# A change to a kernel

A Trainium2 kernel in Tile. Each change is traced through the code before it is run; then its result is given, and at the end why.

## The inputs

The reference program's inputs, by name, type and shape:

~~~text
L0_attn_u: float32 [2, 1024, 128]
L0_attn_W_in: float32 [772, 128]
L0_attn_conv_w: float32 [512, 4]
L0_attn_conv_b: float32 [512]
L0_attn_dt_bias: float32 [4]
L0_attn_A_log: float32 [4]
L0_attn_D: float32 [4]
L0_attn_norm_weight: float32 [256]
L0_attn_W_out: float32 [128, 256]
L0_ffn_w1: float32 [8, 128, 64]
L0_ffn_b1: float32 [8, 64]
L0_ffn_w2: float32 [8, 64, 128]
L0_ffn_b2: float32 [8, 128]
L0_ffn_centroids: float32 [8, 128]
L0_ffn_w_route: float32 [8, 128]
L1_attn_Wq: float32 [128, 128]
L1_attn_Wk: float32 [128, 128]
L1_attn_Wv: float32 [128, 128]
L1_attn_Wb: float32 [128]
L1_attn_ln_g: float32 [128]
L1_attn_ln_b: float32 [128]
L1_ffn_router_w: float32 [8, 128]
L1_ffn_experts_bias: float32 [8]
L1_ffn_w1: float32 [8, 128, 256]
L1_ffn_w3: float32 [8, 128, 256]
L1_ffn_w2: float32 [8, 256, 128]
L1_ffn_sw1: float32 [1, 128, 256]
L1_ffn_sw3: float32 [1, 128, 256]
L1_ffn_sw2: float32 [1, 256, 128]
L2_attn_ln_g: float32 [128]
L2_attn_ln_b: float32 [128]
L2_attn_w_qkv: float32 [128, 384]
L2_attn_b_qkv: float32 [384]
L2_attn_w_gate: float32 [128, 128]
L2_attn_b_gate: float32 [128]
L2_attn_w_proj: float32 [128, 128]
L2_attn_b_proj: float32 [128]
L2_ffn_norm1_w: float32 [128]
L2_ffn_Wq: float32 [128, 128]
L2_ffn_Wk: float32 [128, 32]
L2_ffn_Wv: float32 [128, 32]
L2_ffn_Wo: float32 [128, 128]
L2_ffn_norm2_w: float32 [128]
L2_ffn_router_w: float32 [128, 8]
L2_ffn_router_b: float32 [8]
L2_ffn_W1: float32 [8, 128, 512]
L2_ffn_b1: float32 [8, 512]
L2_ffn_W2: float32 [8, 128, 512]
L2_ffn_b2: float32 [8, 512]
L2_ffn_W3: float32 [8, 512, 128]
L2_ffn_b3: float32 [8, 128]
L3_attn_norm_w: float32 [128]
L3_attn_op_w: float32 [128, 128]
L3_attn_op_b: float32 [128]
L3_attn_f_in_w: float32 [514, 64]
L3_attn_f_conv_w: float32 [384, 4]
L3_attn_f_conv_b: float32 [384]
L3_attn_f_dt_bias: float32 [2]
L3_attn_f_A_log: float32 [2]
L3_attn_f_D: float32 [2]
L3_attn_f_gnorm_w: float32 [128]
L3_attn_f_outp_w: float32 [64, 128]
L3_attn_b_in_w: float32 [514, 64]
L3_attn_b_conv_w: float32 [384, 4]
L3_attn_b_conv_b: float32 [384]
L3_attn_b_dt_bias: float32 [2]
L3_attn_b_A_log: float32 [2]
L3_attn_b_D: float32 [2]
L3_attn_b_gnorm_w: float32 [128]
L3_attn_b_outp_w: float32 [64, 128]
L3_ffn_router_w: float32 [16, 128]
L3_ffn_router_bias: float32 [16]
L3_ffn_up_proj: float32 [16, 128, 64]
L3_ffn_gate_proj: float32 [16, 128, 64]
L3_ffn_down_proj: float32 [16, 64, 128]
L3_ffn_sh_gate: float32 [128, 128]
L3_ffn_sh_up: float32 [128, 128]
L3_ffn_sh_down: float32 [128, 128]
~~~

## The kernel

This version passes the check below. Parts that the changes do not touch are left out, as marked.

~~~python
from contextlib import ExitStack
from itertools import chain
import numpy as np
import concourse.bacc as bacc
import concourse.bass as bass
import concourse.tile as tile
from concourse import mybir
from concourse.bass_utils import run_bass_kernel_spmd
F32 = mybir.dt.float32
F32R = mybir.dt.float32r
I32 = mybir.dt.int32
AF = mybir.ActivationFunctionType
ALU = mybir.AluOpType
AX = mybir.AxisListType
PSUM = bass.MemoryType.PSUM
DRAM = bass.MemoryType.DRAM
P = 128
NB, SEQ = 2, 1024
T = NB * SEQ
NT = T // P
TPB = SEQ // P
G = 4
NG = NT // G
LATE = [b * NG // NB + n for n in range(NG // NB) for b in range(NB)]
# ... lines 25 to 29 left out
    def __init__(self):
        self.parts, self.at, self.n = [], {}, 0
    def add(self, name, a):
        a = np.asarray(a)
        rows, dims = a.shape[0], a.shape[1:]
        flat = np.zeros((P, int(np.prod(dims))), np.float32)
        flat[:rows] = a.reshape(rows, -1)
        self.at[name] = (rows, self.n, dims)
# ... lines 38 to 40 left out
        return np.ascontiguousarray(np.concatenate(self.parts, axis=1))
class View:
    def __init__(self, t, pack):
        self.t, self.at = t, pack.at
    def __getitem__(self, name):
        rows, off, dims = self.at[name]
# ... lines 47 to 99 left out
    copy = np.arange(32) // 8
# ... lines 101 to 113 left out
        same = row // (2 * b) == col // (2 * b)
# ... lines 115 to 154 left out
    wq = np.asarray(i["L2_ffn_Wq"]).reshape(P, 4, 4, 1, 8).transpose(0, 2, 1, 3, 4)
    k.add("wq", np.repeat(wq, 4, axis=3).reshape(P, 4, P))
    wk = np.asarray(i["L2_ffn_Wk"]).reshape(P, 4, 1, 8)
# ... lines 158 to 165 left out
    parts = [
        a("W1"),
        a("W2"),
        a("W3").reshape(8, 4, P, P).transpose(0, 2, 1, 3).reshape(8, P, 512),
        a("b1").reshape(8, 4, P).transpose(0, 2, 1),
        a("b2").reshape(8, 4, P).transpose(0, 2, 1),
        np.broadcast_to(a("b3")[:, None, :], (8, P, P)),
    ]
    return np.concatenate(parts, axis=2)
# ... lines 175 to 199 left out
    nw = np.asarray(i["L3_attn_norm_w"])
# ... lines 201 to 214 left out
class Kern:
    def __init__(self, tc, c):
        self.tc, self.nc, self.c = tc, tc.nc, c
        self.turn = 0
        self.table, self.users, self.ahead = None, [], None
    def phase(self, name):
        table = self.nc.scalar.preload_act_table_set(name)
        for op in self.users or [self.table] * (self.table is not None):
            self.behind(table, op)
        self.table, self.users = table, []
    def act(self, out, in_, func, **kw):
        op = self.nc.scalar.activation(out, in_, func, **kw)
        if self.table is not None:
            self.behind(op, self.table)
        self.users.append(op)
        return op
# ... lines 231 to 236 left out
        w, a = (pool.tile(shape, F32, name="nw" + n, tag="nw" + n + str(shape[-1]), bufs=2) for n in "wa")
        yield lambda: nc.vector.tensor_scalar(w, in_, 0.5 * mul, 0.5 * eps, ALU.mult, ALU.add)
        yield from self.newton_rounds(out, w, a)
    def newton_rounds(self, out, w, a):
        nc = self.nc
        yield lambda: nc.vector.tensor_scalar(out.bitcast(I32), w.bitcast(I32), -0.5, 1593268703.0, ALU.mult, ALU.add)
        for _ in range(3):
            yield lambda: nc.vector.tensor_mul(a, out, out)
            yield lambda: nc.vector.scalar_tensor_tensor(a, a, -1.0, w, ALU.mult, ALU.mult)
            yield lambda: nc.vector.scalar_tensor_tensor(out, a, 1.5, out, ALU.add, ALU.mult)
    def copy(self, out, in_):
        self.turn += 1
        if self.turn % 2:
            self.nc.scalar.copy(out, in_)
        else:
            self.nc.vector.tensor_copy(out, in_)
    def mm(self, out, lhsT, rhs, start=True, stop=True):
        op = self.nc.tensor.matmul(out, lhsT=lhsT, rhs=rhs, start=start, stop=stop)
        if self.ahead is not None:
            self.behind(op, self.ahead)
        self.latest = op
    def to_feature_major(self, ps, src, dst, g):
        pt = ps.tile([P, G, P], F32, name="tp", tag="ps")
        for j in range(G):
            self.nc.tensor.transpose(pt[:, j, :], src(g * G + j), self.c["ident"])
        self.copy(dst[:, g * G * P : (g + 1) * G * P], pt.rearrange("p a b -> p (a b)"))
    def rsqrt(self, out, in_, mul, eps):
        nc = self.nc
        nc.vector.tensor_scalar(out, in_, mul, eps, ALU.mult, ALU.add)
        self.act(out, out, AF.Sqrt)
        nc.vector.reciprocal(out, out)
    def powers(self, out, in_, mul, eps):
        self.nc.vector.tensor_scalar(out, in_, mul, eps, ALU.mult, ALU.add)
        self.act(out, out, AF.Ln)
# ... lines 271 to 278 stand in the diff
            nc.vector.bn_aggr(mv[:, j, :], st)
        if newton:
            self.newton(pool, rs, mv[:, :, 1], 1.0, eps)
        else:
            self.rsqrt(rs, mv[:, :, 1], 1.0, eps)
        return mv, rs
    def mean_squares(self, out, mv, rs):
        self.nc.vector.tensor_mul(out, mv[:, :, 1], rs)
        self.nc.vector.tensor_mul(out, out, rs)
    def normalise(self, pool, ps, x, xn, xT, xs=None, ms=None):
        for g in range(NG):
            mv, rs = self.moments(pool, lambda j: x[:, g * G + j, :], G, 1e-5, "ln")
            if ms is not None:
                self.mean_squares(ms[:, g * G : (g + 1) * G], mv, rs)
            for j in range(G):
                i = g * G + j
                self.nc.vector.tensor_scalar(xn[:, i, :], x[:, i, :], mv[:, j, 0:1], rs[:, j : j + 1], ALU.subtract, ALU.mult)
            if xs is not None:
                keep_rows(self, xs, xn, g)
            self.to_feature_major(ps, lambda i: xn[:, i, :], xT, g)
# ... lines 299 to 302 left out
        before, e, after = self.softplus_parts(pool, out, x, shape)
# ... lines 304 to 308 left out
    def softplus_parts(self, pool, out, x, shape):
# ... lines 310 to 312 left out
        before = [lambda: v.scalar_tensor_tensor(e, x, -1.0, x, ALU.mult, ALU.min)]
        after = [
            lambda: v.tensor_scalar_add(s, e, 2.0),
            lambda: v.reciprocal(s, s),
            lambda: v.tensor_mul(s, s, e),
            lambda: v.tensor_mul(s2, s, s),
            lambda: v.tensor_scalar_mul(q, s2, 1.0 / 17.0),
# ... lines 320 to 325 left out
    def top2(self, pool, lg, E, both=None):
        nc = self.nc
        n_tiles = lg.shape[1]
        big = [P, n_tiles, E]
# ... lines 330 to 349 left out
    def lead(self, pool, m1, m2, first):
        d = pool.tile([P, NT], F32, name="rd", tag="rd")
        self.behind(self.nc.vector.tensor_sub(d, m2, m1), first)
        return d
    def pair_softmax(self, pool, d):
        nc = self.nc
        w = pool.tile([P, NT], F32, name="rw", tag="rw")
        self.act(d, d, AF.Exp)
        nc.vector.tensor_scalar_add(w, d, 1.0)
        nc.vector.reciprocal(w, w)
        nc.vector.tensor_mul(d, d, w)
        return w, d
# ... lines 362 to 371 left out
        lg = pool.tile([P, NT, E], F32, name="lg", tag="lg")
# ... lines 373 to 376 left out
class StateSpace:
    def __init__(self, K, pool, ps, parts):
        self.K, self.pool, self.ps, self.parts = K, pool, ps, parts
        for k, m in enumerate(parts):
            m["state"], m["halo"], m["front"], m["decay"], m["key"] = {}, {}, {}, {}, k
    def steps(self, dt):
        K, pool, ps, parts = self.K, self.pool, self.ps, self.parts
# ... lines 384 to 390 left out
        flat = lambda a: a.rearrange("p a b -> p (a b)")
        for k, m in enumerate(parts):
            nc.vector.tensor_add(dtr[:, k], pdt[:, :, k * H : k * H + H], m["dt_bias"].unsqueeze(1).to_broadcast([P, NT, H]))
        every = lambda a: a.rearrange("p n a b -> p (n a b)")
# ... lines 395 to 409 left out
        K, pool, parts = self.K, self.pool, self.parts
# ... lines 411 to 418 left out
        K, v, parts = self.K, self.K.nc.vector, self.parts
        H, n = parts[0]["H"], len(parts)
        at = slice(b * TPB, (b + 1) * TPB)
        flat = lambda a: a[:, :, at, :].rearrange("p n a b -> p n (a b)")
        pdt = tmp.tile([P, TPB, n * H], F32, name="pdt", bufs=2)
        before = [lambda: v.tensor_mul(pdt, raw, scale.unsqueeze(2).to_broadcast([P, TPB, n * H]))]
        for k, m in enumerate(parts):
            before.append(lambda k=k, m=m: v.tensor_add(self.raw[:, k, at], pdt[:, :, k * H : k * H + H], m["dt_bias"].unsqueeze(1).to_broadcast([P, TPB, H])))
        first, e, after = K.softplus_parts(tmp, flat(self.dt), flat(self.raw), [P, n, TPB * H])
        for k, m in enumerate(parts):
            after.append(lambda k=k, m=m: v.scalar_tensor_tensor(self.dA[:, k, at], self.dt[:, k, at], -1.0, m["rate"].unsqueeze(1).to_broadcast([P, TPB, H]), ALU.mult, ALU.mult))
        return before + first, e, after
    def totals(self, b):
        K, parts, n = self.K, self.parts, len(self.parts)
        H = parts[0]["H"]
        at = slice(b * TPB, (b + 1) * TPB)
# ... lines 435 to 441 left out
    def stacked(self, units):
        K, ps = self.K, self.ps
        nc = K.nc
        W = G * P
# ... lines 446 to 471 left out
    def front(self, units, busy=False):
        nc, K, ps = self.K.nc, self.K, self.ps
        pool = nc.vector if busy else nc.gpsimd
        W = G * P
# ... lines 476 to 480 left out
            xr, xs, sz = tile("xr", [P, nx + 2, W + 3]), tile("xs", [P, nx + 2, W], 4), tile("sz", [P, nx, W], 4)
# ... lines 482 to 501 left out
        for (m, b, n), (_, xr, _, _, _) in zip(units, made):
# ... lines 503 to 516 left out
    def decay(self, m, b, n, home, bufs, busy=False):
        K, ps = self.K, self.ps
# ... lines 519 to 525 left out
        bank = lambda name, shape=[P, W]: ps.tile(shape, F32, name=name, tag="ps")
# ... lines 527 to 546 left out
    def unit(self, m, b, n, busy=False):
        K, ps = self.K, self.ps
# ... lines 549 to 554 left out
        four = [P, G, P]
        W = G * P
        tile = lambda name, shape, bufs=2: self.pool.tile(shape, F32, name="u" + name, tag="u" + name, bufs=bufs)
        bank = lambda name, shape=[P, W]: ps.tile(shape, F32, name=name, tag="ps")
# ... lines 559 to 563 left out
        each = lambda a, k: a[:, i0 : i0 + G, 2 * k : 2 * k + 2].unsqueeze(3).to_broadcast([P, G, 2, 64])
# ... lines 565 to 567 left out
                nc.tensor.transpose(pt[:, j, :], tl(xs[:, k, :], j), c["ident"])
            if k < nx:
                nc.vector.tensor_mul(heads(xdt[:, k]), heads(pt), each(m["dt"], k))
                pool.tensor_mul(heads(xst[:, k]), heads(xdt[:, k]), each(m["rest"], k))
# ... lines 572 to 631 left out
        po = bank("pyo", four)
# ... lines 633 to 638 left out
    live = list(parts)
    while live:
        live = [p for p in live if next(p, p) is not p]
def run(*parts):
    live = [iter(p) for p in parts]
    while live:
        for p in list(live):
            part = next(p, None)
            if part is None:
                live.remove(p)
            else:
                part()
def grp(a, g):
    return a[:, g * G : (g + 1) * G, :]
def layer0(K, x, xn, xT, w, e):
    nc, tc, c = K.nc, K.tc, K.c
    with ExitStack() as es:
        pa = es.enter_context(tc.tile_pool(name="a0", bufs=1))
        pf = es.enter_context(tc.tile_pool(name="f0", bufs=1))
        sa = es.enter_context(tc.tile_pool(name="sa0", bufs=5, space=PSUM))
        sf = es.enter_context(tc.tile_pool(name="sf0", bufs=3, space=PSUM))
        K.phase("sqrt_and_others")
        ms = pf.tile([P, NT], F32, name="ms")
# ... lines 662 to 687 left out
        space = StateSpace(K, pa, sa, [m])
# ... lines 689 to 697 left out
        big = [P, NT, 8]
        lg = pf.tile(big, F32, name="lg")
        nc.vector.tensor_mul(lg, pl[:, :, :8], rn.unsqueeze(2).to_broadcast(big))
        nc.vector.tensor_add(lg, lg, pl[:, :, 8:16])
        m1, m2, _ = K.top2(pf, lg, 8)
        keep = pf.tile(big, F32, name="keep")
# ... lines 704 to 719 left out
        high = pf.tile([32, P], F32R, name="b2h")
        nc.scalar.copy(high, e["b2"])
        nc.vector.scalar_tensor_tensor(b2, high.bitcast(F32), e["blow"], e["b2"], ALU.mult, ALU.add)
        acc = {}
        def experts(g):
# ... lines 725 to 731 left out
            for k in range(4):
                ph = sf.tile([P, 512], F32, name="ph", tag="ps")
                K.mm(ph, e["w1"][:, k * P : (k + 1) * P], xT[:, g * 512 : (g + 1) * 512])
                hT.append(pf.tile([P, 512], F32, name="hT", bufs=6))
# ... lines 736 to 739 left out
            po = sf.tile([P, G, P], F32, name="po", tag="ps")
# ... lines 741 to 746 left out
        for n in range(TPB // G):
            if n:
                K.phase("exp_and_others")
                together(*(space.decay(m, b, n, pa, 2) for b in range(NB)))
                K.phase("gelu_and_others")
            together(*(space.unit(m, b, n) for b in range(NB)))
            for g in LATE[n * NB : n * NB + NB]:
                experts(g)
        K.phase("silu_and_others")
        for g in LATE:
            K.act(acc[g], acc[g], AF.Silu)
# ... lines 758 to 778 stand in the diff
            for n in range(n0, min(n0 + 2, d.n)):
                d.load(loaded[n0][:, n - n0, :], n)
        def block(n0):
            if n0 == 0:
                load_rows(0)
# ... lines 784 to 786 left out
            pair = range(n0, min(n0 + 2, d.n))
# ... lines 788 to 795 left out
                nc.tensor.transpose(pt[:, r, :], xb[:, r, :], c["ident"])
# ... lines 797 to 799 left out
            put = sf.tile([P, 2, 2, P], F32, name="pub", tag="ps")[:, :m]
# ... lines 801 to 805 left out
            sg = pf.tile([P, 2, 2, P], F32, name="sgb", bufs=2)[:, :m]
            nc.scalar.activation(sg, pgt, AF.Silu)
            nc.vector.tensor_mul(hb, sg, put)
            po = sf.tile([P, 2, P], F32, name="pob", tag="ps")[:, :m, :]
            for r in range(m):
                for k in range(2):
                    K.mm(po[:, r, :], hb[:, r, k, :], tw[r][:, 512 + k * P : 512 + (k + 1) * P], k == 0, k == 1)
            yb = pf.tile([P, 2, P], F32, name="yb", bufs=4)[:, :m, :]
            K.copy(yb, po)
# ... lines 815 to 822 stand in the diff
        def shared(g):
            rhs = xT[:, g * 512 : (g + 1) * 512]
            hT = pe.tile([P, 2, 512], F32, name="hT")
            for k in range(2):
                pgt = sf.tile([P, 512], F32, name="pgt", tag="ps")
                put = sf.tile([P, 512], F32, name="put", tag="ps")
                K.mm(pgt, t13[:, 0, k * P : (k + 1) * P], rhs)
# ... lines 830 to 843 stand in the diff
            flat = lambda a: a.rearrange("p a b -> p (a b)")
            kr, vb, kb = tmp("kr"), tmp("vb"), tmp("kb")
            beta = pg.tile([P, G], F32, name="beta", bufs=2)
            kk = pg.tile([P, G], F32, name="kk", bufs=2)
            for j in range(G):
                i = g * G + j
                pk = sa.tile([P, 257], F32, name="pk", tag="ps")
# ... lines 851 to 865 left out
            pq = sa.tile([P, 512], F32, name="pq", tag="ps")
            K.mm(pq, w["wq"], xT[:, g * 512 : (g + 1) * 512])
            nc.scalar.mul(flat(grp(qT, g)), pq, float(P) ** -0.5)
            kT, kbT = tmp("kT"), tmp("kbT")
# ... lines 870 to 872 left out
                    nc.tensor.transpose(pt[:, j, :], src[:, j, :], c["ident"])
# ... lines 874 to 892 left out
                    nc.vector.tensor_sub(TTn, c["ident"].unsqueeze(1).to_broadcast(four), Lm)
                    pt = sa.tile(four, F32, name="pT0", tag="ps")
                    for j in range(G):
                        nc.tensor.transpose(pt[:, j, :], TTn[:, j, :], c["ident"])
# ... lines 897 to 954 left out
        def close(g):
            mv, rs = K.moments(pg, lambda j: o[:, g * G + j, :], G, 1e-5, "lo", True)
            for j in range(G):
                i = g * G + j
                nc.vector.tensor_scalar(o[:, i, :], o[:, i, :], mv[:, j, 0:1], rs[:, j : j + 1], ALU.subtract, ALU.mult)
            nc.gpsimd.tensor_mul(grp(o, g), grp(o, g), w["g"].unsqueeze(1).to_broadcast(four))
            nc.gpsimd.tensor_add(grp(o, g), grp(o, g), w["b"].unsqueeze(1).to_broadcast(four))
# ... lines 962 to 966 left out
        together(*(delta(g, b) for b, g in enumerate(LATE[NB:])))
        for g in LATE[:NB]:
            close(g)
        for t in range(G, TPB):
# ... lines 971 to 996 stand in the diff
                K.sumsq(keep, rs[:, i : i + 1], h[:, i, :])
            at = slice(gs[0] * G, gs[-1] * G + G)
            K.powers(rs[:, at], rs[:, at], 1.0 / P, 1e-6)
            for g in gs:
                normed[g] = keep.tile(four, F32, name="hn", bufs=2)
                for j in range(G):
                    i = g * G + j
                    nc.vector.scalar_tensor_tensor(normed[g][:, j, :], h[:, i, :], rs[:, i : i + 1], w["n2"], ALU.mult, ALU.mult)
                nc.sync.dma_start(inp["lists"][0].rearrange("(i p) d -> p i d", p=P)[:, g * G : (g + 1) * G, :], normed[g])
        def hidden_columns(g, ps, tag):
            pt = ps.tile(four, F32, name="tp", tag=tag)
# ... lines 1008 to 1034 stand in the diff
                    sc = e3.enter_context(tc.tile_pool(name="sc2", bufs=2, space=PSUM))
                    so = e3.enter_context(tc.tile_pool(name="so2", bufs=1, space=PSUM))
                    half = TPB * (TPB + 1) // 2
                    mid = TPB * (TPB + 1) - G * (G + 1) // 2
                    routed = [(half + 6, lambda: norm([0, 1])), (mid + 6, lambda: norm([3]))]
# ... lines 1040 to 1046 stand in the diff
            sa = e2.enter_context(tc.tile_pool(name="sa2", bufs=3, space=PSUM))
            sf = e2.enter_context(tc.tile_pool(name="sf2", bufs=5, space=PSUM))
            norm([2])
            K.table, K.users = None, []
            hidden_columns(2, sf, "ps")
            K.group_logits(sf, "ps", lg, hT, 2, w["wr"], w["br"], 8)
            with tc.tile_pool(name="r2", bufs=1) as pr:
                m1, m2, hot = K.top2(pr, lg, 8)
                d = Dispatch(K, pf, pr, sf, hot, 8, 2 * P, inp["lists"])
                w12 = K.pair_softmax(keep, K.lead(keep, m1, m2, d.last))
# ... lines 1057 to 1069 left out
                t = pf.tile([P, inp["rows"].shape[2]], F32, name="tw", bufs=3)
# ... lines 1071 to 1074 left out
                    nc.tensor.transpose(pt[:, r, :], xb[:, r, :], c["ident"])
# ... lines 1076 to 1080 left out
                    p2 = sf.tile([P, 2, 2 * P], F32, name="p2", tag="ps")
# ... lines 1082 to 1084 left out
                        sg = pf.tile([P, 2 * P], F32, name="sg", bufs=3)
                        nc.scalar.activation(sg, p1[:, k - k0, :], AF.Silu, bias=t[:, 1536 + k : 1537 + k])
                        nc.vector.scalar_tensor_tensor(hh[:, k, :], p2[:, k - k0, :], t[:, 1540 + k : 1541 + k], sg, ALU.add, ALU.mult)
                po = sf.tile([P, 2, P], F32, name="po", tag="ps")
# ... lines 1089 to 1095 left out
        K.table, K.users = None, []
        rows = es.enter_context(tc.tile_pool(name="y2", reuse_waits="tile", bufs=1))
        def gather(g):
            parts = list(d.fetch(rows, h, g, w12))
            parts[-1:] = [lambda last=parts[-1]: (last(), K.act(grp(h, g), grp(h, g), AF.Silu))]
            return parts
        def close(g):
            yield lambda: nc.vector.tensor_mul(grp(h, g), grp(h, g), grp(s, g))
            yield lambda: nc.vector.tensor_add(grp(x, g), grp(x, g), grp(h, g))
        last(gather, close)
class Dispatch:
    def __init__(self, K, keep, pool, ps, chosen, E, R, lists, room=None):
# ... lines 1108 to 1190 left out
    def fetch(self, pool, acc, g, weights, ring=("yt", 4)):
        nc, tc = self.K.nc, self.K.tc
        slots = self.ys.rearrange("(k i p) d -> p k i d", k=2, p=P)
        for k, wk in enumerate(weights):
            y = pool.tile([P, G, P], F32, name="yt", tag=ring[0], bufs=ring[1])
            d = nc.sync.dma_start(y, slots[:, k, g * G : (g + 1) * G, :])
            for q in self.out:
                tc.add_manual_dep(d.ins, q.ins.name, mybir.DependencyInfo(mybir.DependencyClass.Sync, mybir.DependencyReason.DATA), reason="slots of any block")
            for j in range(G):
                i = g * G + j
                yield lambda i=i, row=y[:, j, :], wk=wk: self.K.add_scaled(acc, i, row, wk[:, i : i + 1])
def keep_rows(K, xs, src, g):
    K.nc.sync.dma_start(xs.rearrange("(i p) d -> p i d", p=P)[:, g * G : (g + 1) * G, :], grp(src, g))
def linear_attention(K, pa, sa, xT, r2, w, s, last):
# ... lines 1205 to 1214 left out
    for g in range(NG):
# ... lines 1216 to 1283 left out
        K.copy(aT, pt)
        pp = sa.tile(four, F32, name="pproj", tag="ps")
        for j in range(G):
            K.mm(pp[:, j, :], aT[:, j, :], w["wp"])
        nc.vector.tensor_add(grp(s, g), pp, w["bp"].unsqueeze(1).to_broadcast(four))
        yield
class Attention:
# ... lines 1291 to 1346 stand in the diff
            m = min(512, sb * P - a)
            k = min(4, 1 << (512 // m).bit_length() - 1)
            out += [(a, m, j, k, g, False) for j in range(0, 4, k) for g in range(4)]
        return out
    def maxima(self, sb, shared, sm):
        K, pf, qT, kT = self.K, self.pf, self.qT, self.kT
# ... lines 1353 to 1359 left out
        def bank(a, m, j, k, g, masked):
# ... lines 1361 to 1364 left out
            def scores():
                if not masked:
                    tile.append(sm.tile([P, 512], F32, name="pm", tag="pm"))
                rows = slice(32 * g, 32 * g + 32)
# ... lines 1369 to 1411 left out
    def values(self, sb, tb, prs, so):
        if tb == 0:
            self.po = so.tile([P, 4, P], F32, name="pat", tag="pat")
# ... lines 1415 to 1419 left out
    def close(self, sb, sm):
# ... lines 1421 to 1423 left out
        at = pf.tile([P, P], F32, name="at", bufs=2)
        aT = pf.tile([P, P], F32, name="aT", bufs=2)
        def first():
# ... lines 1427 to 1432 left out
            nc.vector.tensor_mul(at.rearrange("p (g j d) -> p g j d", j=4, d=8), hv[:, :, :, :8], rec.unsqueeze(3).to_broadcast([P, 4, 4, 8]))
        def second():
            pt = sm.tile([P, P], F32, name="patT", tag="pm")
            nc.tensor.transpose(pt, at, c["ident"])
            nc.scalar.copy(aT, pt)
        def third():
            ph = sm.tile([P, P], F32, name="pho", tag="pm")
# ... lines 1440 to 1456 stand in the diff
    plan = []
    for n, (b, sb) in enumerate(tiles):
        plan.append(dict(zip(("masked", "plain", "largest", "turn"), seqs[b].maxima(sb, shared, sm))))
        plan[-1]["due"] = first[n] - (2 if n < 3 else 3)
    later = {}
    for s, part in fill:
# ... lines 1463 to 1478 left out
    def run(parts):
        for t in parts:
            if isinstance(t, dict):
                t["turn"]()
                t["turn"] = None
            else:
                t()
# ... lines 1486 to 1493 left out
    def finish(s):
        for n, p in ready:
            if p["largest"] and (n < 4 or plan[n - 4]["turn"] is None):
                p["largest"]()
                p["largest"] = None
                later.setdefault(max(s + 1, first[n] - 1), []).append(p)
        ready.clear()
    def phase(units):
        for a in range(0, len(units), 3):
            whole(units[a : a + 3])
            rows(units[a : a + 3])
# ... lines 1505 to 1510 left out
    for s, (b, sb, tb) in enumerate(steps):
        A = seqs[b]
# ... lines 1513 to 1530 left out
        def last(A=A, s=s, sb=sb, tb=tb, prs=A.pr):
            A.values(sb, tb, prs, so)
            if tb == sb:
                for n, part in enumerate(A.close(sb, sm)):
                    later.setdefault(s + 3 + n, []).append(part)
# ... lines 1536 to 1538 left out
class Layer3:
    def __init__(self, K, es, x, xn, xT, w, inp):
        self.K, self.x, self.xn, self.xT, self.w, self.inp = K, x, xn, xT, w, inp
        self.es = es
    def front(self, gather, close):
# ... lines 1544 to 1546 left out
        self.pa = pa = es.enter_context(tc.tile_pool(name="a3", reuse_waits="tile", bufs=1, side="right"))
        self.sa = sa = es.enter_context(tc.tile_pool(name="sa3", bufs=4, space=PSUM))
        self.sf = sf = es.enter_context(tc.tile_pool(name="sf3", bufs=3, space=PSUM))
        tmp = es.enter_context(tc.tile_pool(name="t3", reuse_waits="tile", bufs=1, side="right"))
# ... lines 1551 to 1555 left out
        x3 = tc.tile_pool(name="x3", reuse_waits="tile", bufs=1, side="right")
# ... lines 1557 to 1573 left out
        def stats(g):
            b = g * G // TPB
            if b not in mean:
                mean[b] = tmp.tile([P, TPB, 2], F32, name="lnmv", bufs=2)
            for i in range(g * G, g * G + G):
                st = st_of[i] = tmp.tile([P, 6], F32, name="lnst", bufs=8)
                yield lambda st=st, i=i: nc.vector.bn_stats(st, x[:, i, :])
            for i in range(g * G, g * G + G):
                yield lambda st=st_of[i], i=i: nc.vector.bn_aggr(mean[b][:, i - b * TPB, :], st)
        def roots(b):
            var, each = mean[b][:, :, 1], [P, 2, TPB]
            w, a = (tmp.tile(each, F32, name="nw" + n, bufs=2) for n in "wa")
            both, pair = factors[:, :, of(b)], rs[:, of(b)]
            v = nc.vector
            yield lambda: v.tensor_scalar(w[:, 0], var, 0.5, 0.5e-5, ALU.mult, ALU.add)
            yield lambda: v.tensor_scalar(w[:, 1], var, 0.5 * (1.0 + 1e-5), 0.5e-10, ALU.mult, ALU.add)
            yield from K.newton_rounds(both, w, a)
            yield lambda: v.tensor_mul(a[:, 0], w[:, 0], both[:, 0])
            yield lambda: v.scalar_tensor_tensor(pair, a[:, 0], 2.0, pair, ALU.mult, ALU.mult)
        def scaled(g):
            r, b = factors[:, 0], g * G // TPB
            for i in range(g * G, g * G + G):
                yield lambda i=i: nc.vector.tensor_scalar(xn[:, i, :], x[:, i, :], mean[b][:, i - b * TPB, 0:1], r[:, i : i + 1], ALU.subtract, ALU.mult)
# ... lines 1597 to 1602 left out
        def columns(g, xw):
            b, l0 = g * G // TPB, g * G % TPB * P
            pt = sf.tile(four, F32, name="tpx", tag="ps")
            for j in range(G):
                nc.tensor.transpose(pt[:, j, :], xw[:, j, :], c["ident"])
            flat = pt.rearrange("p a b -> p (a b)")
            nc.scalar.copy(X[0][:64, b, l0 + 2 : l0 + 514], flat[:64])
            yield lambda: nc.vector.tensor_copy(X[1][64:, b, l0 : l0 + 512], flat[64:])
            pt = sf.tile(four, F32, name="tp", tag="ps")
            for j in range(G):
                turned[g] = nc.tensor.transpose(pt[:, j, :], xn[:, g * G + j, :], c["ident"])
            nc.scalar.copy(xT[:, g * G * P : (g + 1) * G * P], pt.rearrange("p a b -> p (a b)"))
# ... lines 1615 to 1703 left out
    def rest(self, out):
# ... lines 1705 to 1708 left out
        pf = es.enter_context(tc.tile_pool(name="f3", reuse_waits="tile", bufs=1))
        we = inp["experts"](pf)
        pe = es.enter_context(tc.tile_pool(name="e3", reuse_waits="tile", bufs=1))
# ... lines 1712 to 1764 left out
        def turned(g, ring):
            pt = ring.tile(four, F32, name="pacc", tag="ps")
            for j in range(G):
                i = g * G + j
                nc.tensor.transpose(pt[:, j, :], xT[:, i * P : (i + 1) * P], c["ident"])
            return pt
        def finish(g, by):
            nc.vector.tensor_add(grp(x, g), grp(x, g), grp(s0, g))
            by.dma_start(out[:, g * G : (g + 1) * G, :], grp(x, g))
# ... lines 1774 to 1802 left out
def build(tc, io, packs):
    nc = tc.nc
    with ExitStack() as ctx:
        pool = ctx.enter_context(tc.tile_pool(name="const", bufs=1))
        x = pool.tile([P, NT, P], F32, name="x")
        src = io["x"].rearrange("b (t p) d -> p (b t) d", p=P)
        for g in range(NG):
            nc.sync.dma_start(grp(x, g), src[:, g * G : (g + 1) * G, :])
        xn = pool.tile([P, NT, P], F32, name="xn")
        xT = pool.tile([P, T], F32, name="xT")
# ... lines 1813 to 1817 left out
        dram = ctx.enter_context(tc.tile_pool(name="lists", bufs=1, space=DRAM))
        lists = {n: dram.tile([rows, P], F32, name=n) for n, rows in (("xs", T), ("ys", 2 * T))}
        lists["gt"] = dram.tile([16, T], F32, name="gt")
        views = {}
        with tc.tile_pool(name="const0", bufs=1) as pool0:
            w0 = load(pool0, "l0")
            e0 = load(pool0, "e0")
            layer0(K, x, xn, xT, w0, e0)
        later = ctx.enter_context(tc.tile_pool(name="const3", bufs=1))
        views["l3"] = load(later, "l3")
# ... lines 1828 to 1837 stand in the diff
    packs = {"c": const_pack(), "l0": pack_l0(i), "e0": pack_e0(i), "l1": pack_l1(i), "l2": pack_l2(i), "l3": pack_l3(i), "x3": pack_x3(i), "e3": pack_e3(i)}
    arrays = {n: k.array() for n, k in packs.items()}
    arrays.update(rows1=rows_l1(i), rows2=rows_l2(i))
    arrays["x"] = np.ascontiguousarray(i["L0_attn_u"])
    for n in ("sw1", "sw3", "sw2"):
        arrays[n] = np.ascontiguousarray(i["L1_ffn_" + n])
    nc = bacc.Bacc("TRN2", target_bir_lowering=False, num_devices=1)
    io = {n: nc.dram_tensor(f"in_{n}", a.shape, F32, kind="ExternalInput").ap() for n, a in arrays.items()}
    io["out"] = nc.dram_tensor("out", (NB, SEQ, P), F32, kind="ExternalOutput").ap()
# ... lines 1847 to 1850 left out
~~~

## The check

Each version is built for the chip and then run in the instruction-level simulator with its race detector on. The run must end, and the outputs must be finite and agree with the reference within bounds. A version can fail by a data race, a semaphore race, a deadlock, NaN or inf, wrong values, a read of memory that it has not written, or a refusal by the build. The simulator fills memory that was never written with NaN and refuses most reads of bytes that still belong to an earlier tile. Tile gives a tile its slot at its first write; tiles of one tag take their slots in the order in which the code first writes them, while other ready work may be reordered; a deadlock over slots is found when the kernel is built.

## Change 1, to the kernel above

~~~diff
--- before.py
+++ after.py
@@ -271,8 +271,8 @@
         self.act(out, out, AF.Exp, scale=-0.5)
     def moments(self, pool, src, n, eps, tag, newton=False):
         nc = self.nc
-        mv = pool.tile([P, n, 2], F32, name=tag + "mv", tag=tag + "mv")
-        rs = pool.tile([P, n], F32, name=tag + "rs", tag=tag + "rs")
+        mv = pool.tile([P, n, 2], F32, name=tag + "mv", tag=tag + "mv", bufs=2)
+        rs = pool.tile([P, n], F32, name=tag + "rs", tag=tag + "rs", bufs=2)
         for j in range(n):
             st = pool.tile([P, 6], F32, name=tag + "st", tag=tag + "st", bufs=4)
             nc.vector.bn_stats(st, src(j))
@@ -758,21 +758,22 @@
             nc.vector.tensor_mul(grp(s, g), grp(s, g), acc[g])
             nc.vector.tensor_add(grp(x, g), grp(x, g), grp(s, g))
         K.table, K.users = None, []
-def layer1(K, x, xn, xT, w, inp):
+def layer1(K, x, xn, xT, w, inp, follow):
     nc, tc, c = K.nc, K.tc, K.c
     four = [P, G, P]
-    with ExitStack() as es:
+    with ExitStack() as over, ExitStack() as es:
+        sf = over.enter_context(tc.tile_pool(name="sf1", bufs=4, space=PSUM))
+        pk = over.enter_context(tc.tile_pool(name="w1", bufs=1, side="right"))
         pa = es.enter_context(tc.tile_pool(name="a1", bufs=1))
         pg = es.enter_context(tc.tile_pool(name="g1", bufs=1))
         pf = es.enter_context(tc.tile_pool(name="f1", bufs=1))
         sa = es.enter_context(tc.tile_pool(name="sa1", bufs=4, space=PSUM))
-        sf = es.enter_context(tc.tile_pool(name="sf1", bufs=4, space=PSUM))
         K.normalise(pf, sf, x, xn, xT, inp["lists"][0])
         with tc.tile_pool(name="r1", bufs=1) as pr:
             m1, m2, hot = K.top2(pr, K.logits(pr, sf, xT, w["wr"], w["br"], 8), 8)
-            d = Dispatch(K, pf, pr, sf, hot, 8, P, inp["lists"])
-            w12 = K.pair_softmax(pf, K.lead(pf, m1, m2, d.last))
-        pe = es.enter_context(tc.tile_pool(name="e1", bufs=1))
+            d = Dispatch(K, pk, pr, sf, hot, 8, P, inp["lists"])
+            w12 = K.pair_softmax(pk, K.lead(pk, m1, m2, d.last))
+        pe = over.enter_context(tc.tile_pool(name="e1", bufs=1, side="right"))
         loaded = {}
         def load_rows(n0):
             loaded[n0] = pf.tile([P, 2, P], F32, name="xb", bufs=3)
@@ -815,8 +816,8 @@
             for r, n in enumerate(pair):
                 d.store(yb[:, r, :], n)
         acc = pe.tile([P, NT, P], F32, name="acc")
-        t13 = pf.tile([P, 2, 256], F32, name="t13")
-        t2 = pf.tile([P, 2, P], F32, name="t2")
+        t13 = pe.tile([P, 2, 256], F32, name="t13")
+        t2 = pe.tile([P, 2, P], F32, name="t2")
         nc.sync.dma_start(t13[:, 0, :], inp["sw1"][0])
         nc.sync.dma_start(t13[:, 1, :], inp["sw3"][0])
         nc.sync.dma_start(t2, inp["sw2"][0].rearrange("(k p) m -> p k m", p=P))
@@ -830,14 +831,14 @@
                 K.mm(put, t13[:, 1, k * P : (k + 1) * P], rhs)
                 sg = pe.tile([P, 512], F32, name="sg")
                 nc.scalar.activation(sg, pgt, AF.Silu)
-                nc.vector.tensor_mul(hT[:, k, :], sg, put)
+                yield lambda k=k, sg=sg, put=put: nc.vector.tensor_mul(hT[:, k, :], sg, put)
             po = sf.tile(four, F32, name="po", tag="ps")
             for j in range(G):
                 for k in range(2):
                     K.mm(po[:, j, :], hT[:, k, j * P : (j + 1) * P], t2[:, k, :], k == 0, k == 1)
-            K.copy(grp(acc, g), po)
-        big = lambda n: pa.tile([P, NT, P], F32, name=n)
-        kn, qT, WT, TV, AT = big("kn"), big("qT"), big("WT"), big("TV"), big("AT")
+            nc.scalar.copy(grp(acc, g), po)
+        big = lambda n, pool=pa: pool.tile([P, NT, P], F32, name=n)
+        kn, qT, WT, TV, AT = big("kn"), big("qT"), big("WT", pe), big("TV"), big("AT")
         o = WT
         def delta(g, side):
             tmp = lambda n, bufs=2: pg.tile(four, F32, name=n, tag=n, bufs=bufs)
@@ -971,26 +972,116 @@
             scan(t)
         for g in LATE[NB:]:
             close(g)
-        for g in range(NG):
-            shared(g)
+        es.close()
         K.table, K.users = None, []
-        for g in LATE:
-            run(d.fetch(pe, acc, g, w12))
-            K.act(grp(acc, g), grp(acc, g), AF.Silu)
-            nc.vector.tensor_mul(grp(acc, g), grp(acc, g), grp(o, g))
-            nc.vector.tensor_add(grp(x, g), grp(x, g), grp(acc, g))
-def layer2(K, x, xn, xT, w, inp, last):
-    nc, tc, c = K.nc, K.tc, K.c
-    four = [P, G, P]
-    flat = lambda a: a.rearrange("p a b -> p (a b)")
-    with ExitStack() as es:
-        keep = es.enter_context(tc.tile_pool(name="k2", bufs=1))
-        s = keep.tile([P, NT, P], F32, name="s")
-        h = keep.tile([P, NT, P], F32, name="h")
-        hT = keep.tile([P, T], F32, name="hnT")
-        rs = keep.tile([P, NT], F32, name="rs")
-        lg = keep.tile([P, NT, 8], F32, name="lg")
-        r2 = keep.tile([P, NT], F32, name="r2")
+        def gather(g):
+            parts = list(d.fetch(pe, acc, g, w12))
+            parts[-1:] = [lambda last=parts[-1]: (last(), K.act(grp(acc, g), grp(acc, g), AF.Silu))]
+            return parts
+        def finish(g):
+            yield lambda: nc.vector.tensor_mul(grp(acc, g), grp(acc, g), grp(o, g))
+            yield lambda: nc.vector.tensor_add(grp(x, g), grp(x, g), grp(acc, g))
+        follow(sf, shared, gather, finish)
+class Layer2:
+    def __init__(self, K, es, x, xn, xT, w, inp):
+        self.K, self.es, self.x, self.xn, self.xT, self.w, self.inp = K, es, x, xn, xT, w, inp
+    def front(self, sf, shared, gather, close):
+        K, es, x, xn, xT, w = self.K, self.es, self.x, self.xn, self.xT, self.w
+        nc, tc, c = K.nc, K.tc, K.c
+        four = [P, G, P]
+        v = nc.vector
+        self.keep = keep = es.enter_context(tc.tile_pool(name="k2", reuse_waits="tile", bufs=1))
+        self.s = s = keep.tile([P, NT, P], F32, name="s")
+        self.h = h = keep.tile([P, NT, P], F32, name="h")
+        self.hT = hT = keep.tile([P, T], F32, name="hnT")
+        self.rs = keep.tile([P, NT], F32, name="rs")
+        self.lg = keep.tile([P, NT, 8], F32, name="lg")
+        factors = keep.tile([P, 3, NT], F32, name="ars")
+        self.r2 = factors[:, 2]
+        self.e1 = e1 = es.enter_context(ExitStack())
+        self.pf = pf = e1.enter_context(tc.tile_pool(name="f2", reuse_waits="tile", bufs=1))
+        self.seqs = seqs = [Attention(K, pf, xn, w, h, b) for b in range(NB)]
+        self.shared = constants(K, pf, w)
+        of = lambda b: slice(b * TPB, (b + 1) * TPB)
+        mean, st_of = {}, {}
+        with tc.tile_pool(name="sn2", bufs=4, space=PSUM) as sn, tc.tile_pool(name="p2", reuse_waits="tile", bufs=1) as pp:
+            n1 = w["n1"].rearrange("p (f two) -> p f two", two=2)
+            room = s.rearrange("p a b -> p (a b)").rearrange("p (n t f) -> p n t f", n=4, f=64)
+            turn = {}
+            for n, (name, a) in enumerate((("cos", 0), ("sin", 0), ("cos", 1), ("sin", 1))):
+                turn[name, a] = room[:, n]
+                nc.gpsimd.tensor_mul(turn[name, a], w[name], n1[:, :, a].unsqueeze(1).to_broadcast([P, TPB, 64]))
+            def stats(g):
+                b = g * G // TPB
+                if b not in mean:
+                    mean[b] = pp.tile([P, TPB, 2], F32, name="lnmv", bufs=2)
+                for i in range(g * G, g * G + G):
+                    st = st_of[i] = pp.tile([P, 6], F32, name="lnst", bufs=8)
+                    yield lambda st=st, i=i: v.bn_stats(st, x[:, i, :])
+                for i in range(g * G, g * G + G):
+                    yield lambda st=st_of[i], i=i: v.bn_aggr(mean[b][:, i - b * TPB, :], st)
+            def roots(b):
+                var, each = mean[b][:, :, 1], [P, 3, TPB]
+                q, a = (pp.tile(each, F32, name="nw" + n, bufs=2) for n in "wa")
+                every, pair = factors[:, :, of(b)], factors[:, 1:, of(b)]
+                for n, (by, eps) in enumerate(((1.0, 1e-5), (1.0 + 1e-6, 1e-11), (1.0 + 1e-5, 1e-10))):
+                    yield lambda n=n, by=by, eps=eps: v.tensor_scalar(q[:, n], var, 0.5 * by, 0.5 * eps, ALU.mult, ALU.add)
+                yield from K.newton_rounds(every, q, a)
+                yield lambda: v.tensor_mul(a[:, 0], q[:, 0], factors[:, 0, of(b)])
+                yield lambda: v.scalar_tensor_tensor(pair, a[:, 0].unsqueeze(1).to_broadcast([P, 2, TPB]), 2.0, pair, ALU.mult, ALU.mult)
+            def scaled(g):
+                b = g * G // TPB
+                for i in range(g * G, g * G + G):
+                    yield lambda i=i: v.tensor_scalar(xn[:, i, :], x[:, i, :], mean[b][:, i - b * TPB, 0:1], factors[:, 0, i : i + 1], ALU.subtract, ALU.mult)
+            def turned(g, ring):
+                a = seqs[g * G // TPB]
+                a.columns(ring, a.rotated(pp, g * G % TPB, factors[:, 1], turn), hT, g * G % TPB)
+            def projected(g, ring):
+                return seqs[g * G // TPB].project(pp, ring, hT, g * G % TPB)
+            with tc.manual_schedule(engines={mybir.EngineType.DVE}):
+                run(shared(0), shared(1))
+                run(gather(0))
+                run(shared(2))
+                run(close(0))
+                run(stats(0))
+                run(gather(1))
+                run(close(1))
+                run(stats(1))
+                run(roots(0))
+                run(scaled(0))
+                run(scaled(1))
+                turned(0, sn)
+                turned(1, sn)
+                run(shared(3))
+                run(gather(2))
+                run(close(2))
+                run(stats(2))
+                run(gather(3))
+                run(close(3))
+                run(stats(3))
+                run(projected(0, sn))
+                run(roots(1))
+                run(scaled(2))
+                run(scaled(3))
+                turned(2, sf)
+                turned(3, sf)
+                run(projected(1, sn))
+                run(projected(2, sf))
+                run(projected(3, sf))
+            K.phase("natural_log_exp_and_others")
+            for rate, log in self.inp["rates"]:
+                K.act(rate, log, AF.Exp)
+            for g in range(NG):
+                pt = (sn, sf)[g % 2].tile(four, F32, name="tp", tag="ps")
+                for j in range(G):
+                    nc.tensor.transpose(pt[:, j, :], xn[:, g * G + j, :], c["ident"])
+                nc.scalar.copy(xT[:, g * G * P : (g + 1) * G * P], pt.rearrange("p a b -> p (a b)"))
+    def rest(self, last):
+        K, es, x, xn, xT, w, inp = self.K, self.es, self.x, self.xn, self.xT, self.w, self.inp
+        keep, s, h, hT, rs, lg, r2 = self.keep, self.s, self.h, self.hT, self.rs, self.lg, self.r2
+        nc, tc, c = K.nc, K.tc, K.c
+        four = [P, G, P]
+        flat = lambda a: a.rearrange("p a b -> p (a b)")
         normed = {}
         def norm(gs):
             for i in range(gs[0] * G, gs[-1] * G + G):
@@ -1008,27 +1099,11 @@
             for j in range(G):
                 nc.tensor.transpose(pt[:, j, :], normed[g][:, j, :], c["ident"])
             K.copy(hT[:, g * G * P : (g + 1) * G * P], flat(pt))
-        with ExitStack() as e1:
-            pf = e1.enter_context(tc.tile_pool(name="f2", bufs=1))
-            K.phase("sqrt_and_others")
-            seqs = [Attention(K, pf, xn, w, h, b) for b in range(NB)]
-            ms = keep.tile([P, NT], F32, name="ms")
-            with tc.tile_pool(name="sn2", bufs=8, space=PSUM) as sn, tc.tile_pool(name="p2", bufs=1) as pp:
-                n1 = w["n1"].rearrange("p (f two) -> p f two", two=2)
-                turn = {}
-                for n, a in (("cos", 0), ("sin", 0), ("cos", 1), ("sin", 1)):
-                    turn[n, a] = pp.tile([P, TPB, 64], F32, name=f"{n}{a}")
-                    nc.gpsimd.tensor_mul(turn[n, a], w[n], n1[:, :, a].unsqueeze(1).to_broadcast([P, TPB, 64]))
-                K.normalise(pp, sn, x, xn, xT, None, ms)
-                K.rsqrt(r2, ms, 1.0, 1e-5)
-                for a in seqs:
-                    a.prepare(pp, sn, ms, turn)
-            for rate, log in inp["rates"]:
-                nc.scalar.activation(rate, log, AF.Exp)
+        with self.e1 as e1:
+            pf, seqs = self.pf, self.seqs
             pl = e1.enter_context(tc.tile_pool(name="l2", bufs=1))
             for a in seqs:
                 a.loop = pl
-            K.phase("natural_log_exp_and_others")
             with tc.manual_schedule(engines={mybir.EngineType.PE}):
                 with ExitStack() as e3:
                     sm = e3.enter_context(tc.tile_pool(name="sm2", bufs=3, space=PSUM))
@@ -1040,7 +1115,7 @@
                     for g, s0 in ((0, half + 9), (1, half + 11), (3, mid + 9)):
                         routed.append((s0, lambda g=g: hidden_columns(g, sm, "pm")))
                         routed.append((s0 + 3, lambda g=g: K.group_logits(sm, "pm", lg, hT, g, w["wr"], w["br"], 8)))
-                    softmax_attention(K, pf, sm, sc, so, seqs, routed)
+                    softmax_attention(K, pf, sm, sc, so, seqs, self.shared, routed)
         with ExitStack() as e2:
             pa = e2.enter_context(tc.tile_pool(name="a2", bufs=1))
             pf = e2.enter_context(tc.tile_pool(name="m2", bufs=1))
@@ -1291,56 +1366,53 @@
     def __init__(self, K, pf, xn, w, h, b):
         self.K, self.pf, self.xn, self.w, self.h, self.b = K, pf, xn, w, h, b
         self.mT, self.ao = {}, {}
-    def parts(self, pp, dst, src, low):
-        high = pp.tile([P, 512], F32R, name="high", tag="high", bufs=2)
-        self.K.nc.scalar.copy(high, src)
-        self.K.nc.vector.scalar_tensor_tensor(dst, high.bitcast(F32), low, src, ALU.mult, ALU.add)
-    def prepare(self, pp, sc, ms, turn):
-        K, pf, xn, w, b = self.K, self.pf, self.xn, self.w, self.b
-        nc, c = K.nc, K.c
+        self.qT = pf.tile([P, 4, SEQ], F32R, name="qT", bufs=2)
+        self.kT = pf.tile([P, SEQ], F32R, name="kT", bufs=2)
+        self.va = va = pf.tile([P, TPB, 4, 32], F32, name="va", bufs=2)
+        K.nc.gpsimd.memset(va, 0.0)
+        K.nc.gpsimd.memset(va[:, :, :, 8], 1.0)
+    def rotated(self, pp, t0, ars, turn):
+        K, xn = self.K, self.xn
+        nc = K.nc
         four = [P, G, P]
-        xrT = pp.tile([P, SEQ], F32, name="xrT", bufs=2)
-        rs = pp.tile([P, TPB], F32, name="ars", bufs=2)
-        for g in range(TPB // G):
-            tiles = range(b * TPB + g * G, b * TPB + g * G + G)
-            gr = rs[:, g * G : (g + 1) * G]
-            K.rsqrt(gr, ms[:, tiles.start : tiles.stop], 1.0, 1e-6)
-            xw = pp.tile(four, F32, name="xw", bufs=2)
-            for j, i in enumerate(tiles):
-                nc.scalar.activation(xw[:, j, :], xn[:, i, :], AF.Copy, scale=gr[:, j : j + 1])
-            pair = xw.rearrange("p t (f two) -> p t f two", two=2)
-            xe, xo = pair[:, :, :, 0], pair[:, :, :, 1]
-            at = slice(g * G, g * G + G)
-            cose, sine, coso, sino = (turn[n, a][:, at, :] for a in range(2) for n in ("cos", "sin"))
-            xr = pp.tile(four, F32, name="xr", bufs=2)
-            t2 = pp.tile([P, G, 64], F32, name="t2", bufs=2)
-            t3 = pp.tile([P, G, 64], F32, name="t3", bufs=2)
-            nc.gpsimd.tensor_mul(xr[:, :, :64], xe, cose)
-            nc.gpsimd.tensor_mul(t2, xo, sino)
-            nc.gpsimd.tensor_sub(xr[:, :, :64], xr[:, :, :64], t2)
-            nc.gpsimd.tensor_mul(xr[:, :, 64:], xe, sine)
-            nc.gpsimd.tensor_mul(t3, xo, coso)
-            nc.gpsimd.tensor_add(xr[:, :, 64:], xr[:, :, 64:], t3)
-            K.to_feature_major(sc, lambda i: xr[:, i % G, :], xrT, g)
-        self.qT = qT = pf.tile([P, 4, SEQ], F32R, name="qT", bufs=2)
-        self.kT = kT = pf.tile([P, SEQ], F32R, name="kT", bufs=2)
-        self.va = va = pf.tile([P, TPB, 4, 32], F32, name="va", bufs=2)
-        nc.gpsimd.memset(va, 0.0)
-        nc.gpsimd.memset(va[:, :, :, 8], 1.0)
-        for g in range(TPB // G):
-            cols = slice(g * 512, (g + 1) * 512)
-            pk = sc.tile([P, 512], F32, name="pk", tag="ps")
-            K.mm(pk, w["wk"], xrT[:, cols])
-            self.parts(pp, kT[:, cols], pk, w["klow"])
-            for j in range(4):
-                pq = sc.tile([P, 512], F32, name="pq", tag="ps")
-                K.mm(pq, w["wq"][:, j, :], xrT[:, cols])
-                self.parts(pp, qT[:, j, cols], pq, w["qlow"])
-            pv = sc.tile([P, G, 32], F32, name="pv", tag="ps")
-            for j in range(G):
-                i = g * G + j
-                K.mm(pv[:, j, :], xrT[:, i * P : (i + 1) * P], w["wv"])
-            nc.vector.tensor_copy(va[:, g * G : (g + 1) * G, :, :8], pv.rearrange("p t (g d) -> p t g d", d=8))
+        xw = pp.tile(four, F32, name="xw", bufs=2)
+        for j in range(G):
+            i = self.b * TPB + t0 + j
+            nc.scalar.activation(xw[:, j, :], xn[:, i, :], AF.Copy, scale=ars[:, i : i + 1])
+        pair = xw.rearrange("p t (f two) -> p t f two", two=2)
+        xe, xo = pair[:, :, :, 0], pair[:, :, :, 1]
+        cose, sine, coso, sino = (turn[n, a][:, t0 : t0 + G, :] for a in range(2) for n in ("cos", "sin"))
+        xr = pp.tile(four, F32, name="xr", bufs=2)
+        t2 = pp.tile([P, G, 64], F32, name="t2", bufs=2)
+        t3 = pp.tile([P, G, 64], F32, name="t3", bufs=2)
+        nc.gpsimd.tensor_mul(xr[:, :, :64], xe, cose)
+        nc.gpsimd.tensor_mul(t2, xo, sino)
+        nc.gpsimd.tensor_sub(xr[:, :, :64], xr[:, :, :64], t2)
+        nc.gpsimd.tensor_mul(xr[:, :, 64:], xe, sine)
+        nc.gpsimd.tensor_mul(t3, xo, coso)
+        nc.gpsimd.tensor_add(xr[:, :, 64:], xr[:, :, 64:], t3)
+        return xr
+    def columns(self, ring, xr, xrT, t0):
+        nc, c = self.K.nc, self.K.c
+        pt = ring.tile([P, G, P], F32, name="tp", tag="ps")
+        for j in range(G):
+            nc.tensor.transpose(pt[:, j, :], xr[:, j, :], c["ident"])
+        at = self.b * SEQ + t0 * P
+        nc.scalar.copy(xrT[:, at : at + 512], pt.rearrange("p a b -> p (a b)"))
+    def project(self, pp, ring, xrT, t0):
+        K, w = self.K, self.w
+        at = self.b * SEQ + t0 * P
+        src, cols = xrT[:, at : at + 512], slice(t0 * P, t0 * P + 512)
+        for dst, by, low in ((self.kT[:, cols], w["wk"], w["klow"]), *((self.qT[:, j, cols], w["wq"][:, j, :], w["qlow"]) for j in range(4))):
+            pq = ring.tile([P, 512], F32, name="pq", tag="ps")
+            K.mm(pq, by, src)
+            high = pp.tile([P, 512], F32R, name="high", tag="high", bufs=2)
+            K.nc.scalar.copy(high, pq)
+            yield lambda dst=dst, high=high, low=low, pq=pq: K.nc.vector.scalar_tensor_tensor(dst, high.bitcast(F32), low, pq, ALU.mult, ALU.add)
+        pv = ring.tile([P, G, 32], F32, name="pv", tag="ps")
+        for j in range(G):
+            K.mm(pv[:, j, :], src[:, j * P : (j + 1) * P], w["wv"])
+        yield lambda: K.nc.vector.tensor_copy(self.va[:, t0 : t0 + G, :, :8], pv.rearrange("p t (g d) -> p t g d", d=8))
     def banks(self, sb):
         out = [(sb * P, P, 0, 4, g, True) for g in range(4)]
         for a in range(0, sb * P, 512):
@@ -1440,17 +1512,21 @@
             K.mm(ph, aT, w["wo"])
             nc.vector.tensor_add(self.h[:, i, :], ph, self.xn[:, i, :])
         return first, second, third
-def softmax_attention(K, pf, sm, sc, so, seqs, fill):
+def constants(K, pf, w):
     nc, c = K.nc, K.c
     four = [P, G, P]
     shared = {n: pf.tile(s, F32R, name=n + "R") for n, s in (("ident", [P, P]), ("ones", [P, P]), ("nge", four), ("nle", four))}
-    nc.vector.tensor_copy(shared["ident"], c["ident"])
-    nc.vector.tensor_copy(shared["ones"], c["ones"])
+    nc.scalar.copy(shared["ident"], c["ident"])
+    nc.scalar.copy(shared["ones"], c["ones"])
     for n in ("nge", "nle"):
-        nc.vector.tensor_copy(shared[n], seqs[0].w[n].unsqueeze(1).to_broadcast(four))
+        nc.scalar.copy(shared[n], w[n].unsqueeze(1).to_broadcast(four))
     shared["mp"] = [pf.tile(four, F32R, name=f"mp{n}") for n in range(4)]
     for t in shared["mp"]:
-        nc.vector.memset(t.bitcast(F32), 0.0)
+        nc.gpsimd.memset(t.bitcast(F32), 0.0)
+    return shared
+def softmax_attention(K, pf, sm, sc, so, seqs, shared, fill):
+    nc, c = K.nc, K.c
+    four = [P, G, P]
     tiles = shared["order"] = [(0, n) for n in range(TPB)] + [(1, n) for n in (*range(G, TPB), *range(G - 1, -1, -1))]
     steps = [(b, sb, tb) for b, sb in tiles for tb in range(sb + 1)]
     first = [steps.index((b, sb, 0)) for b, sb in tiles]
@@ -1828,10 +1904,12 @@
         pair = lists["xs"], lists["ys"]
         with tc.tile_pool(name="const2", bufs=1) as pool0:
             views.update((n, load(pool0, n)) for n in ("l1", "l2"))
-            layer1(K, x, xn, xT, views["l1"], {"rows": io["rows1"], "lists": pair, **{n: io[n] for n in ("sw1", "sw3", "sw2")}})
             rates = {d: later.tile([P, 2], F32, name=d + "rate") for d in "fb"}
             third = Layer3(K, ctx, x, xn, xT, views["l3"], {"rates": rates, "load": lambda pool: load(pool, "x3", nc.sync), "experts": lambda pool: load(pool, "e3", nc.sync), "gates": lists["gt"]})
-            layer2(K, x, xn, xT, views["l2"], {"rows": io["rows2"], "lists": pair, "rates": [(rates[d], views["l3"][d + "A_log"]) for d in "fb"]}, third.front)
+            with ExitStack() as held:
+                second = Layer2(K, held, x, xn, xT, views["l2"], {"rows": io["rows2"], "lists": pair, "rates": [(rates[d], views["l3"][d + "A_log"]) for d in "fb"]})
+                layer1(K, x, xn, xT, views["l1"], {"rows": io["rows1"], "lists": pair, **{n: io[n] for n in ("sw1", "sw3", "sw2")}}, second.front)
+                second.rest(third.front)
         third.rest(io["out"].rearrange("b (t p) d -> p (b t) d", p=P))
 def kernel(**inputs):
     i = {n: np.asarray(a) for n, a in inputs.items()}
~~~

### Trace

1. The hunks in order.
 - `moments`: "mv" and "rs" tags go to `bufs=2`.
 - `layer1` head: PSUM pool `sf1` (4 banks) and SBUF pools `w1` and `e1` move to an outer stack `over`, the SBUF ones on the right side. Dispatch and `w12` live in `w1`.
 - `t13`, `t2` and `WT` move to `pe` (`e1`).
 - `shared(g)` becomes a generator with one yield per `k`, around the write of `hT`. Its last copy becomes `nc.scalar.copy`.
 - The tail of `layer1`: `es.close()`, then `gather` and `finish`, and a call of `follow`.
 - `layer2` becomes class `Layer2`, with `front` (DVE under `manual_schedule`) and `rest`. New tiles are `factors` [P,3,NT], `room` inside `s`, "lnmv", "lnst", "nww", "nwa", and pool `sn2` with 4 banks instead of 8.
 - `rest` loses the old preparation block and re-enters `self.e1`.
 - `Attention`: `prepare` splits into `rotated`, `columns` and `project`; `qT`, `kT` and `va` are made in the constructor.
 - `constants` is split off from `softmax_attention`, with copies on ScalarE and memsets on GpSimd.
 - `build`: `rates` and `third` are made before `layer1`, and `Layer2` uses a stack `held`.

2. `moments` with two buffers. Is a read lost to slot rotation? `mv` and `rs` are taken and used inside one call or by its caller before the next call's slot comes round, and Tile orders reuse. A [P,4,2] tile is 32 bytes, so growth is negligible. Nothing fails here.

3. PSUM totals. In `layer1`, `sf1` 4 + `sa1` 4 = 8 banks. `es.close()` releases `sa1` before `follow` opens `sn2` with 4, again 8. `sn2` closes inside `front`, and `sf1` closes when `over` exits, before `second.rest`. There `sm2` 3 + `sc2` 4 (two tiles of two banks each) + `so2` 1 = 8. The Trainium skill gives 8 banks per partition, so these fit.

4. Lifetimes after `es.close()`. `gather` and `finish` read `acc`, `o`, `w12`, `d`, `t13` and `t2`. `o = WT` and `WT` is now `big("WT", pe)`; `acc`, `t13` and `t2` are in `pe`; `d` and `w12` use `pk`. All are in `over`, which is still open while `follow` runs. No freed tile is read by a printed line.

5. `shared` under `run`. Lines from `shared`: `hT = pe.tile([P, 2, 512], F32, name="hT")` and `sg = pe.tile([P, 512], F32, name="sg")`. Neither gives `bufs`, and the pool is `tc.tile_pool(name="e1", bufs=1, side="right")`. Each name is its own tag, so `hT` has one slot and `sg` has one slot.
 The old caller ran `for g in range(NG): shared(g)`, one call whole before the next. The new first line is `run(shared(0), shared(1))`.
 `run` goes round its live generators: it takes `next(p, None)` and calls the part. The trips are:
 - Trip 1, shared(0): makes hT#0, does the k=0 matmuls, ScalarE writes sg#0, yields; the part is mul A0: hT#0[:,0] from sg#0.
 - Trip 1, shared(1): makes hT#1, does the k=0 matmuls, ScalarE writes sg#1, yields; the part is mul B0: hT#1[:,0] from sg#1.
 - Trip 2, shared(0): k=1, ScalarE writes sg#2; mul A1: hT#0[:,1] from sg#2.
 - Trip 2, shared(1): k=1, sg#3; mul B1: hT#1[:,1] from sg#3.
 - Trip 3: shared(0) emits its `po` matmuls, which read hT#0, and ends; then shared(1) does likewise.

6. Does the single slot of `hT` allow this order? hT#1 gets its slot at its first write, B0. With one slot, B0 waits for the release of hT#0, which depends on all accessors of hT#0: A0, A1 and the `po` matmuls of trip 3. DVE is in `tc.manual_schedule(engines={mybir.EngineType.DVE})`, whose visible purpose is to fix the order of VectorE to the code's: A0, B0, A1, B1. B0 therefore waits for A1, which stands behind B0.

7. Could the scheduler escape by issuing A1 before B0, if the manual order were looser than supposed? A1 reads sg#2. `sg` also has one slot and its tiles are first written in code order: sg#0, sg#1, sg#2. sg#2 needs sg#1 released, and sg#1's reader is B0. The chain is B0 → release of hT#0 → A1 → sg#2 → release of sg#1 → B0. This closes without any assumption on the order of DVE.

8. Does anything break the chain? The lambda binds `sg=sg, put=put`, so each mul reads its own tile; `hT` is a local of each generator, so hT#0 and hT#1 are distinct tiles. Left-out lines cannot change a tile's slot count here: both calls are printed in full, and lines 823 to 833 are all visible across the listing and the hunk. PSUM adds nothing: four `sf` slots hold pgt and put of both generators. The cycle stands, and it involves slots, so the build finds it.

9. Could the build stop earlier over space? `e1` holds `acc` 8192 bytes, `WT` 8192, `t13` 2048, `t2` 1024, `hT` 4096, `sg` 2048 and four "yt" of 2048 per partition, about 33 KiB. `WT`, `t13` and `t2` only moved there. The total with the `l1` and `l2` packs and the left-out tiles cannot be formed. After `es.close()` the left side has room again for `k2` and `f2`. No printed line shows an overflow.

10. `front` otherwise. `factors` is written by `newton_rounds(every, q, a)` over `[P, 3, TPB]`, and every column of `q` is written first by the three `tensor_scalar` calls. `a[:, 0]` then holds w·r, and `pair` is scaled by twice that: rs² · var in effect, as `mean_squares` built. `mean[b]` is filled by stats(0) and stats(1) before roots(0), and by stats(2) and stats(3) before roots(1). `room` is 4·8·64 = 2048 elements, exactly `s`. These close.

11. `project`. `high` has two slots, and each is read by the part emitted straight after its copy. Every call is alone in its `run`, so the rings move on. `gather(g)` takes two "yt" of four slots, and the DMA precedes its readers. These also close.

12. `constants`. Copies on ScalarE write SBUF F32R tiles from SBUF sources, and the memsets on GpSimd touch SBUF only, so PSUM is not involved. `self.rates` in `front` is read through `self.inp["rates"]`, which `Layer2` receives before `layer1` runs. `rest` uses `self.shared`, set in `front`.

13. Weighing. One fault was found, and it is certain on every schedule: the interleaved `run(shared(0), shared(1))` needs two live `hT` tiles where tag `hT` has one slot, and the single `sg` slot ties the knot even if DVE could be reordered. It is met at build, when slots are assigned. The rest of the change closes as far as it is printed, with a space refusal as the only unformed alternative. The forecast is a deadlock.

Verdict before the run: it deadlocks (chance of passing: 4 in 100).

### Result

The version deadlocked.

~~~text
DeadlockException: Deadlock detected!
Tile yt_4231 (needed by I-4232, InstDMACopy from kernel.py::1271) is waiting for a slot of tag 'yt' (without tag= or offset=, a tile's tag is its name) of pool 'e1' (bufs=4); all of that tag's slots are held by yt_4061, yt_4063, yt_4114, yt_4116.
Tile hT_4019 (needed by I-4026, InstTensorTensor from kernel.py::834) is waiting for a slot of tag 'hT' (without tag= or offset=, a tile's tag is its name) of pool 'e1' (bufs=1); all of that tag's slots are held by hT_4011.
Tile sg_4031 (needed by I-4032, InstActivation from kernel.py::833) is waiting for a slot of tag 'sg' (without tag= or offset=, a tile's tag is its name) of pool 'e1' (bufs=1); all of that tag's slots are held by sg_4024.
Tile put_4035 (needed by I-4037, InstMatmult from kernel.py::254) is waiting for a slot of tag 'ps' of pool 'sf1' (bufs=4); all of that tag's slots are held by pgt_4027, pgt_4034, put_4021, put_4028.
If the tiles on a line above must be live at the same time, raise bufs= for their tag or give some of them another tag.
  line 1925, in kernel: with tile.TileContext(nc, schedule_with_timeline_sim=True) as tc:
~~~

## Trying a fix

Steps 5 to 7 found it. hT_4019 is hT#1, needed by B0, I-4026, behind hT_4011, hT#0, in the one slot. sg_4031 is sg#2, behind sg_4024, sg#1, which waits for B0. The repair must let both hT tiles live.

~~~diff
--- before.py
+++ after.py
@@ -824,5 +824,5 @@
         def shared(g):
             rhs = xT[:, g * 512 : (g + 1) * 512]
-            hT = pe.tile([P, 2, 512], F32, name="hT")
+            hT = pe.tile([P, 2, 512], F32, name="hT", bufs=2)
             for k in range(2):
                 pgt = sf.tile([P, 512], F32, name="pgt", tag="ps")
~~~

With two slots B0 runs after A0 and frees sg#1, so one sg slot still serves A0, B0, A1, B1 in turn. The puts leave PSUM in the same order and the yt tiles follow. Pool e1 grows by 4096 bytes per partition, and the whole space total cannot be formed from the printed lines. That, or a later fault in the new front that the deadlock hid, is the remaining risk. Chance of passing: 82 in 100.

The patched version was refused by the build.

~~~text
ValueError: Not enough space for pool "e1" with 37 kb per partition, max_allocated=0 in MemoryType.SB. There was 35.875 kb per partition left
  Pool allocated at kernel.py:776
  line 1926, in kernel: build(tc, io, packs)
  line 1881, in build: with ExitStack() as ctx:
~~~

### A second try, on top of the first

The run does not disprove the first cause; it shows that the patch fell short. The build refused it over space before any deadlock could be looked for. Pool "e1" asks for 37 kb: acc 8, WT 8, t13 2, t2 1, two hT 8, sg 2, four yt 8. The message leaves 35.875 kb, so the second hT slot overshoots by 1.125 kb. With one hT slot the pool needs 33 kb, and that version got past this check. The repair must therefore do with one live hT. The line of change 1 that asks for two is `run(shared(0), shared(1))`; the other calls run one generator each. Running the two in turn is chosen over fewer yt slots, because it leaves the DMA ring of gather as it is.

~~~diff
--- before.py
+++ after.py
@@ -824,5 +824,5 @@
         def shared(g):
             rhs = xT[:, g * 512 : (g + 1) * 512]
-            hT = pe.tile([P, 2, 512], F32, name="hT", bufs=2)
+            hT = pe.tile([P, 2, 512], F32, name="hT")
             for k in range(2):
                 pgt = sf.tile([P, 512], F32, name="pgt", tag="ps")
@@ -1040,5 +1040,6 @@
                 return seqs[g * G // TPB].project(pp, ring, hT, g * G % TPB)
             with tc.manual_schedule(engines={mybir.EngineType.DVE}):
-                run(shared(0), shared(1))
+                run(shared(0))
+                run(shared(1))
                 run(gather(0))
                 run(shared(2))
~~~

VectorE's order becomes A0, A1, B0, B1. The po matmuls that read hT#0 wait for nothing of shared(1), so hT#0 is released before B0, and sg#0 to sg#3 follow each other. Of the four sf slots one generator needs at most its pgt and put pairs and po in turn. Pool e1 is back at 33 kb, the size that the first build accepted. What remains is a fault in values, or a race, behind the deadlock. Chance of passing: 88 in 100.

The patched version passed the check.

The run confirms, in the simulator and not on a chip, that the two calls in turn pass with pool e1 at 33 kb. The patch cures the fault: one `hT` is finished before the next is written. It gives up the interleaving of shared(0) and shared(1) on VectorE, one line of change 1, and keeps the rest. The first try says that the repair must let both `hT` tiles live; the pass with one slot shows that it need not. The second says that it must do with one live `hT`; that does not follow from the space either. With three "yt" slots and two of `hT` the pool would need 35 kb, which is less than the 35.875 kb left; no run tried that.

## Why change 1 failed

A slot goes to the next tile of its tag only after all accessors of the tile in it, and the order in which `run` calls the parts decides which accessors can come first. The slot counts are in the code. Before the change, `for g in range(NG): shared(g)` took each call through its `po` matmuls before the next one made its `hT`, so one slot was enough.

The second rule is one of space: a second buffer costs its full size per partition, and the pool has to fit in what the others leave. On that the first try failed.

On a chip. The build stops while the instructions are being ordered, so no program exists and nothing reaches a chip.

The trace in hindsight. Steps 5 to 7 decided it, and the message names both waits, `hT` and `sg`. Step 10 says "rs² · var in effect, as `mean_squares` built", which is false. `q[:, 0]` is half of (var + 1e-5), so the last operation multiplies `pair` by (var + 1e-5)·rs. That is the square root of var + 1e-5, and it gives the finished reciprocal root that the old code took of `ms` by `K.rsqrt`. The step's verdict on that part stands. Step 4 lists `t13` and `t2` among what `gather` and `finish` read, but only `shared` reads them; they are in `pe`, so its verdict stands too. Step 1 says that pool `w1` moves to the outer stack, but the old code has no such pool: it is new, and `d` and `w12` move into it from `f1`. Step 12 speaks of `self.rates`, a name the printed code does not have: `front` loops over `self.inp["rates"]` directly. Step 9's doubt over space is settled by the runs: the patched version fits with the step's 33 KiB, which recounts to 33792 bytes, while the first try, 4096 bytes larger, was refused.

To carry over. When a change interleaves two generators that each create tiles of one tag, compare the number of live tiles of each tag with its `bufs`, and follow who must run before the first one is released. Before raising `bufs`, check that the larger pool still fits.
